# A change to a kernel

A Trainium2 kernel in raw Bass. Each change is traced through the code before it is run; then its result is given, and at the end why.

## The inputs

From the reference program:

~~~python
kernel_name = 'mk_vit_tower_d1_tok_img768_9ef5e4'
~~~

The reference program's inputs, by name, type and shape:

~~~text
x: float32 [4, 3, 224, 224]
L0_tok_p1_kqv_w: float32 [192, 27]
L0_tok_p1_kqv_b: float32 [192]
L0_tok_p1_proj_w: float32 [64, 64]
L0_tok_p1_proj_b: float32 [64]
L0_tok_p1_n1_g: float32 [27]
L0_tok_p1_n1_b: float32 [27]
L0_tok_p1_n2_g: float32 [64]
L0_tok_p1_n2_b: float32 [64]
L0_tok_p1_m1_w: float32 [64, 64]
L0_tok_p1_m1_b: float32 [64]
L0_tok_p1_m2_w: float32 [64, 64]
L0_tok_p1_m2_b: float32 [64]
L0_tok_p1_w: float32 [32, 64]
L0_tok_p2_kqv_w: float32 [192, 576]
L0_tok_p2_kqv_b: float32 [192]
L0_tok_p2_proj_w: float32 [64, 64]
L0_tok_p2_proj_b: float32 [64]
L0_tok_p2_n1_g: float32 [576]
L0_tok_p2_n1_b: float32 [576]
L0_tok_p2_n2_g: float32 [64]
L0_tok_p2_n2_b: float32 [64]
L0_tok_p2_m1_w: float32 [64, 64]
L0_tok_p2_m1_b: float32 [64]
L0_tok_p2_m2_w: float32 [64, 64]
L0_tok_p2_m2_b: float32 [64]
L0_tok_p2_w: float32 [32, 64]
L0_tok_proj_w: float32 [768, 576]
L0_tok_proj_b: float32 [768]
L0_attn_A: float32 [768, 16]
L0_attn_W_B: float32 [768, 16]
L0_attn_b_B: float32 [16]
L0_attn_W_C: float32 [768, 16]
L0_attn_b_C: float32 [16]
L0_attn_W_D: float32 [768, 1]
L0_attn_b_D: float32 [1]
L0_attn_p_Delta: float32 [768]
L0_ffn_enc_w: float32 [768, 64]
L0_ffn_enc_b: float32 [64]
L0_ffn_sw_w: float32 [64, 8]
L0_ffn_sw_b: float32 [8]
L0_ffn_w1: float32 [8, 768, 64]
L0_ffn_b1: float32 [8, 64]
L0_ffn_w2: float32 [8, 64, 768]
L0_ffn_b2: float32 [8, 768]
~~~

## The kernel

This version passes the check below. Parts that the changes do not touch are left out, as marked.

~~~python
from contextlib import ExitStack
import numpy as np
import concourse.bass as bass
from concourse import mybir
F32 = mybir.dt.float32
BF16 = mybir.dt.bfloat16
ALU = mybir.AluOpType
ACT = mybir.ActivationFunctionType
B = 4
IMG = 224
G = 4
F1 = 27
# ... lines 13 to 16 left out
T = 448
CH = 112
NCH = T // CH
U = 4
R1 = T // IMG
GROWS = IMG // G
# ... lines 23 to 39 left out
def performer1(nc, sem, x, w, c, t1):
    with ExitStack() as ctx:
        def sb(name, shape):
            return ctx.enter_context(nc.sbuf_tensor(name, shape, F32))
        ps = ctx.enter_context(nc.psum_tensor("ps1", [128, 8, 512], F32))
        def bank(k, n=T, rows=128):
            return ps[0:rows, k, 0:n]
        def pair(u):
# ... lines 48 to 52 left out
        def pair_banks(u):
            return ps[:, pair(u):pair(u) + 2, 0:T]
        half = (slice(0, 64), slice(64, 128))
        def at(n):
            return (0, 2, 5)[n % 3] if n < LEAD else 0
        def token_rows(n):
            return ps[0:CH, at(n):at(n) + 2, :].rearrange("p k (c n) -> p k c n", c=2)
        ident = sb("ident", [128, 128])
# ... lines 61 to 103 left out
        kp = sb("kp", [CH, 2, NCH, 128])
        ht = sb("ht", [CH, 2, NCH, 128])
# ... lines 106 to 113 left out
        loads = [(ident, c["ident"]), (bd32, c["bd32"]), (srep, c["srep"]), (cen1, c["cen1"]),
# ... lines 115 to 163 left out
        s_st = [sem("p1_out_stored_even"), sem("p1_out_stored_odd")]
# ... lines 165 to 170 left out
        def _(sp):
# ... lines 172 to 174 left out
            for quad in range(NU1 // U):
                b, j = divmod(quad, J1)
                after(sp, s_cen, U * (quad - 1))
                for g in range(G):
                    for ch in range(3):
                        row = GROWS * g + j * (R1 * U)
                        src = bass.AP(x.tensor, (b * 3 + ch) * (XROWS * XP) + row * XP,
                                      [[XP, 3], [1, 3], [1, R1 * U * XP]])
                        sp.dma_start(xt[32 * g + 9 * ch:32 * g + 9 * ch + 9, quad % 2, :],
                                     src).then_inc(s_x[quad % 2], 16)
        @block.gpsimd
        def _(pool):
# ... lines 187 to 190 left out
            for u in range(NU1):
                b, s = divmod(u, BU1)
                pool.wait_ge(s_ob, u + 1)
                for p in range(2):
                    for gl_ in range(2):
                        row = 1 + GROWS * (2 * p + gl_) + R1 * s
                        dst = bass.AP(t1.tensor, b * (E * T1ROWS * IMG) + row * IMG, [[T1ROWS * IMG, E], [1, T]])
                        pool.dma_start(dst, ob[64 * gl_:64 * gl_ + 64, u % 2, p, :]).then_inc(s_st[u % 2], 16)
            pool.wait_ge(s_zst, 16)
            for par in range(2):
                pool.wait_ge(s_st[par], 64 * (NU1 // 2))
        @block.tensor
        def _(pe):
# ... lines 204 to 220 left out
            def quadrants(u, weights, data):
                for p in range(2):
                    for r in range(2):
                        last = mm(ps[half[r ^ p], pair(u) + p, 0:T], weights[half[r], half[r]],
                                  data[half[r], p, :], start=True, stop=True)
                return last
            def centre(n):
# ... lines 228 to 232 left out
                mm(bank(at(n)), cen1[:, :], rows[:, :, 0:IMG], start=True, stop=True).then_inc(s_cen, 1)
            def variance(n):
                pe.wait_ge(s_sq, n + 1)
                mm(bank(at(n) + 1), mean27[:, :], sq[:, n % 2, :], start=True, stop=True).then_inc(s_var, 1)
            def k_form(n):
                pe.wait_ge(s_h, n + 1)
                mm(bank(at(n)), gkq[:, 0, :], h[:, n % HR, :], start=True, stop=True).then_inc(s_gk, 1)
            def tokens(n):
                pe.wait_ge(s_hu, n + 1)
                for ch in range(NCH):
                    cs = slice(ch * CH, ch * CH + CH)
                    o = ps[0:CH, at(n) + ch // 2, 256 * (ch % 2):256 * (ch % 2) + 256]
# ... lines 245 to 247 left out
            def keys(n):
# ... lines 249 to 251 left out
                for ch in range(NCH):
                    last = mm(bank(7, 128), kp[:, n % 2, ch, :], ht[:, n % 2, ch, :],
                              start=(n % BU1 == 0 and ch == 0), stop=(n % BU1 == BU1 - 1 and ch == NCH - 1))
# ... lines 255 to 276 left out
            def y_product(u):
# ... lines 278 to 282 left out
                for p in range(2):
                    mm(bank(pair(u) + p), myb[half[p], b % 2, p], qpn[half[p], u % 3, :], start=True, stop=False)
                for p in range(2):
                    last = mm(bank(pair(u) + p), wvyb[half[p], p], h[half[p], u % HR, :], start=False, stop=True)
# ... lines 287 to 368 left out
        def _(act):
# ... lines 370 to 373 left out
            def key_features(n):
                act.wait_ge(s_tok, n + 1)
                fn(kp[:, n % 2].rearrange("p (k c) n -> p k c n", k=2), token_rows(n)[:, :, :, 0:128],
# ... lines 377 to 383 left out
            def y_deviation(u):
                act.wait_ge(s_var2, u + 1)
                fn(rs2[:, u % 2, 0, :], bank(pair(u)), ACT.Ln, bias=eps64[:, :]).then_inc(s_ln2, 1)
                for r in range(2):
                    fn(rs2[half[1 - r], u % 2, 1, :], ps[half[r], pair(u) + 1, 0:T], ACT.Ln,
# ... lines 389 to 394 left out
            for n in range(SLOTS + 1):
# ... lines 396 to 398 left out
                if n < NU1:
                    act.wait_ge(s_cen, n + 1)
                    fn(sq[:, n % 2, :], bank(at(n)), ACT.Square).then_inc(s_sq, 1)
                    act.wait_ge(s_var, n + 1)
                    fn(rs[:, n % 2, :], bank(at(n) + 1), ACT.Ln, bias=eps1[:, :]).then_inc(s_ln, 1)
# ... lines 404 to 430 left out
        def _(dve):
# ... lines 432 to 434 left out
            def spread(a):
                return a.unsqueeze(1).to_broadcast([128, 2, 64])
# ... lines 437 to 460 left out
            cp(wki[:, 128:256], ident[:, :]).then_inc(s_prep, 1)
            for dst, lo in ((wki[:, 0:128].rearrange("p (g m) -> p g m", g=4), 0), (wwq[:, :, :], 32)):
                tt(dst, ps[:, 4, lo:lo + 32].unsqueeze(1).to_broadcast([128, 4, 32]),
# ... lines 464 to 468 left out
            def centred_scaled(n):
                dve.wait_ge(s_rs, n + 1)
                tt(h[:, n % HR, :], bank(at(n)), rs[:, n % 2, :], ALU.mult).then_inc(s_h, 1)
            def k_form(n):
                dve.wait_ge(s_gk, n + 1)
                tt(hu[:, n % 2, :], bank(at(n)), h[:, n % HR, :], ALU.mult).then_inc(s_hu, 1)
# ... lines 475 to 485 left out
            def out_sum(u):
                dve.wait_ge(s_o, u + 1)
                after(dve, s_st[u % 2], 64 * (u // 2))
# ... lines 489 to 548 left out
BP = BU // 2
NP = NU // 2
RV = BP + 6
RQ = RV // 2
# ... lines 553 to 560 left out
def performer2(nc, sem, w, c, t1, t2):
    with ExitStack() as ctx:
        def sb(name, shape):
            return ctx.enter_context(nc.sbuf_tensor(name, shape, F32))
        ps = ctx.enter_context(nc.psum_tensor("ps2", [128, 8, 512], F32))
        def bank(k, n=T, rows=128):
            return ps[0:rows, k, 0:n]
        half = (slice(0, 64), slice(64, 128))
        turned = ps[0:CH, 3:5, :].rearrange("p k (c n) -> p k c n", c=2)
# ... lines 570 to 573 left out
        ident = sb("ident2", [128, 128])
# ... lines 575 to 635 left out
        kp = sb("kp2", [128, T])
        vt = sb("vt2", [CH, NCH, 192])
        vp = sb("v_pairs", [128, RV, T])
# ... lines 639 to 645 left out
        loads = [(ident, c["ident"]), (ones576, c["ones576"]), (sqk, c["sqk"]), (dd64, c["dd64"]),
# ... lines 647 to 654 left out
        s_set = sem("p2_buffers_set")
# ... lines 656 to 663 left out
        s_st = sem("p2_statistics")
# ... lines 665 to 708 left out
        def _(sp):
# ... lines 710 to 733 left out
            sp.wait_ge(s_set, 3)
# ... lines 735 to 739 left out
            for own in half:
                sp.dma_start(wc[own, 1, :], wb[:, 2, :]).then_inc(s_wc, 16)
# ... lines 742 to 749 left out
        def _(pool):
            add = nc.gpsimd.tensor_tensor
            pool.memset(ob[0:64, 0, 0, 0:S2], 0.0).then_inc(s_zero, 1)
            pool.memset(xt[:, :, :, :], 0.0).then_inc(s_set, 1)
            pool.memset(x4[:, :, :, :], 0.0).then_inc(s_set, 1)
# ... lines 755 to 759 left out
            pool.sem_inc(s_set, 1)
# ... lines 761 to 769 left out
            for m in range(NU):
                n = m // 2
                pool.wait_ge(s_x[n % 3], 128 * (n // 3 + 1))
                after(pool, s_st, n - 1)
# ... lines 774 to 777 left out
        def _(pe):
# ... lines 779 to 807 left out
            def statistics(n):
# ... lines 809 to 817 left out
                last.then_inc(s_st, 1)
            def taps(n, o):
                cols = slice(64 * o, 64 * o + 64)
                for j in range(3):
                    for g in range(2):
                        mm(ps[half[g], o, 0:T], wa[:, j, cols],
                           xt[:, 2 * (n % 3) + g, 0:TR2, j:j + 2 * S2 - 1:2], start=(j == 0), stop=False)
                for g in range(2):
                    mm(ps[half[g], o, 0:T], wc[:, 0, cols], x4[:, 2 * (n % 3) + g, :, 0:2 * S2 - 1:2],
# ... lines 827 to 841 left out
                if n % BP == 1:
                    after(pe, s_yw, 3 * (n // BP))
                taps(n, 2)
                for g in range(2):
                    last = last_tap(n, 2, g, g)
                last.then_inc(s_v, 1)
            def logits(n):
                at = (half[1 - n % 2], half[n % 2])
                pe.wait_ge(s_kqn, n + 1)
                after(pe, s_kp, 2 * n)
                after(pe, s_kva, 2 * n)
                for o in range(2):
                    mm(ps[at[o], 5, 0:T], wf2[:, :], kq[:, o, :], start=True, stop=False)
                pe.wait_ge(s_kqs, 2 * (n + 1))
                for o in range(2):
                    last = mm(ps[at[o], 5, 0:T], sqk[:, :], kqs[:, o, :], start=False, stop=True)
                last.then_inc(s_lg, 1)
            def transposes(n):
                own = half[1 - n % 2]
# ... lines 861 to 872 stand in the diff
                for ch in range(NCH):
                    last = mm(ps[:, 5, 448:512], vt[:, ch, 0:128], vt[:, ch, 128:192],
                              start=(ch == 0), stop=(ch == NCH - 1))
                last.then_inc(s_kv, 1)
            def matrix(b):
                pe.wait_ge(s_mw, 2 * (b + 1))
                pe.wait_ge(s_vn, BP * (b + 1))
                mm(bank(2, 129), kvr[:, :, :].rearrange("p a m -> p (a m)"), rr[:, :], start=True, stop=False)
                mm(bank(2, 129), srep[:, :], rows[:, :], start=False, stop=True).then_inc(s_mp, 1)
            def quadrants(q, weights, data, start):
                for p in range(2):
                    for r in range(2):
                        last = mm(ps[half[r ^ p], quad_banks(q) + p, 0:T], weights[half[r], half[r]], data(p, r),
                                  start=start, stop=True)
                return last
            def from_q(q, weights):
                for p in range(2):
                    mm(bank(quad_banks(q) + p), weights[half[p], q // J2 % 2].rearrange("p a m -> p (a m)"),
                       qq[half[p], q % RQ, :], start=True, stop=False)
            def second(stage, q):
                b = q // J2
                at, u = 2 * q % RV, q % 2
# ... lines 895 to 902 left out
                if stage == 1:
                    pe.wait_ge(s_qn, q + 1)
                    from_q(q, ycw)
                    quadrants(q, c64bd, lambda p, r: vp[half[r], at + p, :], False).then_inc(s_yc, 1)
# ... lines 907 to 940 left out
        def _(act):
# ... lines 942 to 948 left out
            def features(n):
                b, i = divmod(n, BP)
                own, other = half[1 - n % 2], half[n % 2]
# ... lines 952 to 957 left out
                fn(kp[own, :], ps[own, 5, 0:T], ACT.Exp, bias=blq[own, n % 2:n % 2 + 1],
                   accum_out=ks[own, b % 2, i // 2:i // 2 + 1]).then_inc(s_kp, 1)
# ... lines 960 to 980 left out
            for n in range(LAST):
                u = n % 2
                if n < NP:
                    act.wait_ge(s_st, n + 1)
# ... lines 985 to 1012 left out
        def _(dve):
# ... lines 1014 to 1021 left out
            tt(wa[:, :, :], wa[:, :, :], ga[:, :].unsqueeze(2).to_broadcast([128, 3, 192]), ALU.mult).then_inc(s_pd, 1)
            tt(wb[:, :, :], wb[:, :, :], gb[:, :].unsqueeze(2).to_broadcast([64, 3, 192]), ALU.mult).then_inc(s_pd, 1)
# ... lines 1024 to 1026 left out
            cp(bvr[:, :], bv[:, :].to_broadcast([64, 128])).then_inc(s_pd, 1)
            dve.wait_ge(s_pd, 4)
            dve.wait_ge(s_pm, 2)
            tt(wa[:, :, :], wa[:, :, :], bank(4, 192).unsqueeze(1).to_broadcast([128, 3, 192]),
               ALU.subtract).then_inc(s_pd, 1)
            tt(wb[:, :, :], wb[:, :, :], bank(4, 192, 64).unsqueeze(1).to_broadcast([64, 3, 192]),
# ... lines 1033 to 1044 left out
            def operands(b):
                dve.wait_ge(s_kva, 2 * BP * (b + 1))
                after(dve, s_mp, b)
                cp(kvr[:, :, :], kvacc[:, b % 2, :].unsqueeze(1).to_broadcast([128, 4, 32])).then_inc(s_mw, 1)
# ... lines 1049 to 1052 left out
            def weights(b):
                dve.wait_ge(s_mp, b + 1)
                ts(kps[:, b % 2:b % 2 + 1], ps[:, 2, 128:129], 1.0 / M, None, ALU.mult).then_inc(s_kps, 1)
                for dst, lo, mask in ((ycw, 64, pm2s), (yw, 0, pm2)):
                    nc.vector.scalar_tensor_tensor(dst[:, b % 2], ps[:, 2, lo:lo + 64].unsqueeze(1)
                                                   .to_broadcast([128, 2, 64]), 1.0 / M, mask[:, :, :], ALU.mult,
# ... lines 1059 to 1061 left out
            def second(stage, q):
# ... lines 1063 to 1080 left out
                if stage == 4:
                    at = 2 * q % RV
                    dve.wait_ge(s_o, q + 1)
                    after(dve, s_t2[u], 64 * (q // 2))
                    nc.vector.scalar_tensor_tensor(ob[:, u], both(q), bo[:, :], vp[:, at:at + 2, :], ALU.add,
                                                   ALU.add).then_inc(s_ob, 1)
            for n in range(LAST):
# ... lines 1088 to 1099 left out
                if n < NP:
# ... lines 1101 to 1104 left out
                    tt(kq[:, :, :], ps[:, 0:2, 0:T], rs[:, u:u + 1, :].to_broadcast([128, 2, T]),
# ... lines 1106 to 1112 left out
                if n < NP:
                    dve.wait_ge(s_v, n + 1)
                    if n >= RV:
                        dve.wait_ge(s_ob, (n - RV) // 2 + 1)
                    tt(vp[:, n % RV, :], bank(2), rs[:, u, :], ALU.mult).then_inc(s_vn, 1)
# ... lines 1118 to 1122 left out
                    after(dve, s_mw, 2 * (b - 1))
                    for g in range(2):
                        kv = ps[half[g], 5, 448 + 32 * g:480 + 32 * g]
                        if r == 0:
                            cp(kvacc[half[g], b % 2, :], kv).then_inc(s_kva, 1)
                        else:
                            dve.wait_ge(s_kva, 2 * (n - 1))
                            tt(kvacc[half[g], b % 2, :], kvacc[half[g], b % 2, :], kv, ALU.add).then_inc(s_kva, 1)
S3 = S2 // 2
L = S3 * S3
TR3 = T // S3
J3 = S3 // TR3
D = 768
DC = D // 128
N = 16
Q = N // 4
NX = 8
NR = 64
MT = NX * NR // 128
# ... lines 1142 to 1147 stand in the diff
CAP = 30.0
def others(n):
    i, k = divmod(n, STEPS)
    return i * (STEPS - len(OWN)) + sum(j not in OWN for j in range(k + 1))
def owned(n):
    return n + 1 - others(n)
def tail(nc, sem, w, c, t2, w1c, xd, dd, bcd, out):
    with ExitStack() as ctx:
        def sb(name, shape, dt=F32):
            return ctx.enter_context(nc.sbuf_tensor(name, shape, dt))
        ps = ctx.enter_context(nc.psum_tensor("ps3", [128, 8, 512], F32))
        def bank(k, n=T, rows=slice(0, 128)):
# ... lines 1160 to 1189 stand in the diff
        wv = sb("w1_or_w2", [128, MT * D])
        b1 = sb("b1", [128, MT])
        dg = sb("dg3", [128, 4 * STEPS, 32])
        x3 = sb("x3", [128, TR3 + 1, S2 + 2])
        h = sb("h3", [128, 3, DC, T])
        sq = sb("sq3", [128, 3, T])
        rs1 = sb("rs1", [128, T])
        rs2 = sb("rs2t", [128, T])
# ... lines 1198 to 1208 stand in the diff
        m1 = sb("mx8", [CH, NCH])
        m2 = sb("my8", [CH, NCH])
        sm = sb("sm8", [CH, NCH])
        gm = sb("gm", [128, MT, T])
        ot = sb("ot", [CH, 2, D])
        ai, sel32, encb, wm = gm[:, 0, 0:4 * STEPS], gm[:, 1, 0:32], gm[:, 2, 0:CH], gm[:, 3, 0:6]
        few, up = slice(64, 64 + FEW), slice(64, 128)
        wpj = wpb[0:64, :].rearrange("p (j d) -> p j d", d=D)
        sel8 = wpb[few, 0:MT * 128].rearrange("p (m d) -> p m d", d=128)
        b2 = wpb[few, MT * 128:MT * 128 + D]
        rest = MT * 128 + D
        oh8 = wpb[few, rest:rest + T]
        xe = wpb[up, rest + T:rest + 2 * T]
        sw = wpb[up, rest + 2 * T:rest + 2 * T + NX]
        w1 = wv[:, :].rearrange("p (c m) -> p c m", c=DC)
        w2 = wv[:, :].rearrange("p (m d) -> p m d", d=D)
        br, cr = slice(0, N), slice(32, 32 + N)
        loads = [(ident[:, :], c["ident"]), (jm[:, :], c["jm768"]), (sel32[:, :], c["sel32"]),
                 (sel8, c["sel8"]), (desc[:, :, :], c["desc"]), (eps[:, :], c["eps64"]), (e8[:, :], c["e8"]),
                 (cap[:, :], c["cap"]), (wpa[:, :, :], w["wpa"]), (wpj, w["wpb"]), (pbias[:, :], w["pbias"]),
                 (wbc[:, :, :], w["wbc"]), (wz[:, :, :], w["wz"]), (bbc[:, :], w["bbc"]), (pd[:, :], w["pd"]),
                 (bd[:, :], w["bd"]), (aa[:, :], w["aa"]), (enc[:, :, :], w["enc"]), (encb[up, :], w["encb"]),
# ... lines 1231 to 1233 left out
        s_set = sem("t_buffers_set")
# ... lines 1235 to 1274 left out
        s_st = sem("t_last_states_kept")
# ... lines 1276 to 1309 left out
        def _(sp):
# ... lines 1311 to 1325 left out
                sp.wait_ge(s_hw, DC * (i + 1))
                store(h[:, i % 3], xd, i, s_xst, s_xr)
            def store_delta(i):
                sp.wait_ge(s_dl, DC * (i + 1))
                store(dl, dd, i, s_dst, s_dr)
            def store_bc(i):
                sp.wait_ge(s_bcs, 2 * (i + 1))
                for q in range(Q):
                    after(sp, s_lb[q], 16 * (i - 1))
                    after(sp, s_lc[q], 16 * (i - 1))
                sp.dma_start(bcd[i % 2, 0], bcs[br, :]).then_inc(s_bst, 16)
                sp.dma_start(bcd[i % 2, 1], bcs[cr, :]).then_inc(s_bst, 16)
            def spread(i, dc):
                if i == UNITS:
                    return
                if dc == 0:
                    sp.wait_ge(s_xst, 64 * (i + 1))
                    sp.wait_ge(s_dst, 64 * (i + 1))
                read = STEPS * i + Q * (dc - 1)
# ... lines 1345 to 1351 stand in the diff
                             bass.AP(dd.tensor, at, src)).then_inc(s_dr[dc % 2], 16)
            def spread_row(dst, i, which, q):
                return sp.dma_start(dst, bass.AP(bcd.tensor, ((i % 2) * 2 + which) * (N * T) + 4 * q * T,
                                                 [[0, 32], [T, 4], [1, T]]))
            def spread_b(i, q):
                if i < UNITS:
                    sp.wait_ge(s_bst, 32 * (i + 1))
                    after(sp, s_v, STEPS * (i - 1) + STEPS - Q + q + 1)
                    spread_row(bt[:, q, :], i, 0, q).then_inc(s_lb[q], 16)
            def spread_c(i, q):
                if i < UNITS:
                    for own in (True, False):
                        k = max((k for k in range(q, STEPS, Q) if (k in OWN) == own), default=None)
                        if i >= 1 and k is not None:
                            n = STEPS * (i - 1) + k
                            sp.wait_ge(s_cv if own else s_cm, 2 * owned(n) if own else others(n))
                    spread_row(ct[:, q, :], i, 1, q).then_inc(s_lc[q], 16)
# ... lines 1369 to 1375 stand in the diff
            sp.wait_ge(s_w1c, 16)
            load_x(1)
            store_h(0)
            store_bc(0)
            for q in range(Q):
                spread_b(0, q)
                spread_c(0, q)
            store_delta(0)
            spread(0, 0)
            for i in range(UNITS):
                for k in range(STEPS):
                    if k % 4 == 0 and k < STEPS - 4:
                        spread(i, k // 4 + 1)
                    if i >= 1 and k == 0:
                        spread_b(i, 3)
                    if i >= 1 and k < 3:
                        spread_c(i, k + 1)
                    if k == 1 and i >= 2:
                        sp.wait_ge(s_o, 2 * NCH * (i - 1))
# ... lines 1395 to 1405 left out
                        store_delta(i + 1)
                    if k == 20:
                        spread(i + 1, 0)
                    if k > 20:
                        spread_b(i + 1, k - 21)
                    if k == 23:
                        spread_c(i + 1, 0)
            sp.wait_ge(s_o, 2 * NCH * (UNITS - 1))
            sp.dma_start(w1, w1c).then_inc(s_wv, 16)
            sp.wait_ge(s_hm, MT * UNITS)
            sp.dma_start(w2, w["w2"]).then_inc(s_wv, 16)
        @block.gpsimd
        def _(pool):
            tt = nc.gpsimd.tensor_tensor
            def weigh_in(i, k):
                dc, q = divmod(k, Q)
                if dc == 0:
                    pool.wait_ge(s_lb[q], 16 * (i + 1))
                if q == 0:
# ... lines 1425 to 1431 stand in the diff
                if dc == 0:
                    pool.wait_ge(s_lc[q], 16 * (i + 1))
                if k in OWN:
# ... lines 1435 to 1447 stand in the diff
               ai[:, :].unsqueeze(2).to_broadcast([128, 4 * STEPS, 32]), ALU.mult).then_inc(s_dgm, 1)
            for i in range(UNITS):
                for k in range(STEPS):
                    weigh_in(i, k)
                    if k >= 2:
                        weigh_out(i, k - 2)
                    elif i >= 1:
                        weigh_out(i - 1, STEPS - 2 + k)
            for k in range(STEPS - 2, STEPS):
                weigh_out(UNITS - 1, k)
        @block.tensor
        def _(pe):
            mm = nc.tensor.matmul
            def squares_sum(i, ln, into, chunks):
                for dc in chunks:
                    pe.wait_ge(s_sq[ln], DC * i + dc + 1)
                    mm(into, jm[:, :], sq[:, dc % 3, :], start=(dc == 0), stop=(dc == DC - 1)).then_inc(s_var[ln], 1)
            def over_chunks(into, weights, i):
                for dc in range(DC):
# ... lines 1467 to 1474 left out
            def front(i, k):
                if P_PJ <= k < P_PJ + DC:
                    dc = k - P_PJ
                    cols = slice(128 * dc, 128 * dc + 128)
# ... lines 1479 to 1483 left out
                    taps(bank(BF), lambda j: wpa[:, j, cols], lambda j: wpj[:, j, cols])
# ... lines 1485 to 1487 left out
                if k == P_VAR[0]:
                    pe.wait_ge(s_mu, i + 1)
                    squares_sum(i, 0, bank(BF), range(0, 3))
                if k == P_VAR[1]:
                    squares_sum(i, 0, bank(BF), range(3, DC))
                if k == P_Z:
                    pe.wait_ge(s_ln[0], i + 1)
                    over_chunks(bank(BF), lambda dc: wz[:, dc, :], i).then_inc(s_z, 1)
                if k == P_BC:
                    after(pe, s_he, MT * (i - 1))
                    over_chunks(ps[0:48, BS, 0:T], lambda dc: wbc[:, dc, :], i).then_inc(s_bc, 1)
            def step(i, k):
                dc, q = divmod(k, Q)
                n = STEPS * i + k
                if q == 0:
                    after(pe, s_hy, DC * i + dc)
                if k in OWN:
                    pe.wait_ge(s_cv, 2 * owned(n))
# ... lines 1506 to 1512 stand in the diff
                    mm(bank(YB), ident[:, :], h[:, i % 3, dc, :], start=False, stop=True).then_inc(s_hs, 1)
            def mlp(i, k):
                if k == P_SQ[0]:
                    after(pe, s_oa, 2 * NCH * i)
                    pe.wait_ge(s_bcs, 2 * min(i + 2, UNITS))
                    squares_sum(i, 1, bank(BS), range(0, 3))
                if k == P_MEAN:
                    pe.wait_ge(s_hy, DC * (i + 1))
                    over_chunks(bank(BX), lambda dc: jm[:, :], i).then_inc(s_mean, 1)
                if k == P_SQ[1]:
                    squares_sum(i, 1, bank(BS), range(3, DC))
                if k == P_ENC:
                    pe.wait_ge(s_ms, i + 1)
                    over_chunks(ps[up, BX, 0:T], lambda dc: enc[:, dc, :], i).then_inc(s_en, 1)
                if P_IN <= k < P_IN + MT:
                    m = k - P_IN
                    if m == 0:
                        pe.wait_ge(s_wv, 16 * (2 * i + 1))
# ... lines 1531 to 1534 left out
                if k == P_LOG:
                    pe.wait_ge(s_xe, i + 1)
                    for ch in range(NCH):
                        at = NX * ch
                        last = mm(ps[0:CH, BX, at:at + NX], xe[:, ch * CH:ch * CH + CH], sw, start=True, stop=True)
                    last.then_inc(s_lgp, 1)
                if k == P_TURN:
                    pe.wait_ge(s_r, ROUTE * (i + 1))
                    for ch in range(NCH):
                        last = mm(ps[few, BX, ch * CH:ch * CH + CH], eq[:, ch, :], ident[0:CH, 0:CH],
# ... lines 1545 to 1557 left out
                for o in range(2 * NCH):
                    if P_OUT[o] != k:
                        continue
                    ch, half = divmod(o, 2)
                    cs, lo = slice(ch * CH, ch * CH + CH), half * (D // 2)
# ... lines 1563 to 1565 left out
                    if o >= 2:
                        pe.wait_ge(s_oa, 2 * NCH * i + o - 1)
                    into = ps[0:CH, pair_bank(o), :]
# ... lines 1569 to 1571 left out
                    for j in range(DC // 2):
                        last = mm(into[:, 128 * j:128 * j + 128], h[:, i % 3, half * (DC // 2) + j, cs],
                                  ident[:, :], start=False, stop=(j == DC // 2 - 1))
# ... lines 1575 to 1578 left out
            mm(ps[0:CH, YB, 0:NX], encb[up, :], sw, start=True, stop=True).then_inc(s_pm, 1)
# ... lines 1580 to 1601 left out
        def _(act):
# ... lines 1603 to 1612 left out
            def front(i, k):
                dc = k - A_HW
                if 0 <= dc < DC:
                    act.wait_ge(s_pj, (DC + 1) * i + dc + 1)
                    if dc == 0:
                        after(act, s_o, 2 * NCH * (i - 2))
                    fn(h[:, i % 3, dc, :], bank(BF), ACT.Identity, bias=pbias[:, dc:dc + 1]).then_inc(s_hw, 1)
                if k == A_MU:
                    act.wait_ge(s_pj, (DC + 1) * (i + 1))
                    fn(means(i), ps[few, BF, 0:T], ACT.Identity, bias=mub[few, :]).then_inc(s_mu, 1)
# ... lines 1623 to 1627 left out
                if k == A_RS:
                    act.wait_ge(s_var[0], DC * (i + 1))
                    after(act, s_bcs, 2 * i)
                    fn(rs1[:, :], bank(BF), ACT.Ln, bias=eps[:, :]).then_inc(s_ln[0], 1)
                    act.wait_ge(s_ln[0], i + 1)
                    fn(rs1[:, :], rs1[:, :], ACT.Exp, scale=-0.5).then_inc(s_rs[0], 1)
                for half in range(2):
                    if k == A_MX[half]:
                        act.wait_ge(s_zs, i + 1)
                        after(act, s_dst, 64 * i)
                        for dc in range(3 * half, 3 * half + 3):
                            fn(dl[:, dc, :], bank(BF), ACT.Relu, scale=-1.0, bias=pc[:, dc:dc + 1]).then_inc(s_mx, 1)
                for half in range(2):
                    if k == A_SP[half]:
                        part = dl[:, 3 * half:3 * half + 3, :]
                        act.wait_ge(s_mx, DC * i + 3 * half + 3)
                        fn(part, part, ACT.Exp, scale=-1.0, bias=cap[:, :]).then_inc(s_ea, 1)
                        act.wait_ge(s_ea, 2 * i + half + 1)
                        fn(part, part, ACT.Ln, bias=1.0).then_inc(s_l1, 1)
            def keep_states(i, k):
                n = STEPS * i + k
# ... lines 1649 to 1655 stand in the diff
                    return
# ... lines 1657 to 1663 stand in the diff
                if k in OWN:
                    act.wait_ge(s_cv, 2 * owned(n) + pair - 1)
                    at = 4 * k + 2 * pair
                    fn(st[:, at:at + 2], decays(pair)[:, :, T - 1], ACT.Copy).then_inc(s_sv, 1)
                    act.wait_ge(s_sv, 2 * owned(n) + pair - 1)
                else:
                    act.wait_ge(s_sc, 2 * others(n) + pair - 1)
            def add_to_h(i, dc):
                act.wait_ge(s_hs, DC * i + dc + 1)
                if dc == 0:
                    act.wait_ge(s_xst, 64 * (i + 1))
                fn(h[:, i % 3, dc, :], bank(YB), ACT.Copy).then_inc(s_hy, 1)
            def step(i, k):
                dc, q = divmod(k, Q)
                n = STEPS * i + k
                if q == 0:
                    act.wait_ge(s_dr[dc % 2], 16 * ((DC // 2) * i + dc // 2 + 1))
                for g in range(4):
                    if g % 2 == 0 and n > 0:
                        free_pair(n - 1, g // 2)
                    fn(decay(g), dr[:, dc % 2, g, :], ACT.Exp,
                       scale=aa[:, 4 * k + g:4 * k + g + 1]).then_inc(s_a, 1)
            def mlp(i, k):
# ... lines 1687 to 1695 left out
                if k == A_RS2:
                    act.wait_ge(s_vr, i + 1)
                    fn(rs2[:, :], bank(BS), ACT.Ln, bias=eps[:, :]).then_inc(s_ln[1], 1)
                    act.wait_ge(s_ln[1], i + 1)
                    fn(rs2[:, :], rs2[:, :], ACT.Exp, scale=-0.5).then_inc(s_rs[1], 1)
                if k == A_EX:
                    act.wait_ge(s_r, ROUTE * i + 3)
                    fn(ex[:, :, :], ps[0:CH, BX, 0:NCH * NX].rearrange("p (h e) -> p h e", e=NX),
                       ACT.Exp).then_inc(s_rx, 1)
                if k == A_GL:
                    for m in range(MT):
                        act.wait_ge(s_he, MT * i + m + 1)
                        fn(gm[:, m, :], gm[:, m, :], ACT.Gelu, bias=b1[:, m:m + 1]).then_inc(s_gl, 1)
                    act.preload_act_table_set(BOTH)
                for o in range(2 * NCH):
                    if A_OUT[o] != k:
                        continue
                    ch, half = divmod(o, 2)
                    act.wait_ge(s_o, 2 * NCH * i + o + 1)
                    if half == 0:
                        after(act, s_out[ch % 2], 16 * (2 * i + ch // 2))
                    fn(ot[:, ch % 2, half * (D // 2):(half + 1) * (D // 2)], ps[0:CH, pair_bank(o), 0:D // 2],
                       ACT.Copy).then_inc(s_oa, 1)
                    if half == 1:
                        act.wait_ge(s_oa, 2 * NCH * i + o + 1)
                        dst = bass.AP(out.tensor, b * (L * D) + s * (T * D) + ch * CH * D, [[D, CH], [1, D]])
                        act.dma_start(dst, ot[:, ch % 2, :]).then_inc(s_out[ch % 2], 16)
# ... lines 1723 to 1729 stand in the diff
            for i in range(UNITS + 1):
                for k in range(TAIL if i == UNITS else STEPS):
                    if i >= 1 and k == 3:
                        add_to_h(i - 1, DC - 1)
                    if i < UNITS and k >= 7 and k % 4 == 3:
                        add_to_h(i, k // 4 - 1)
                    if i < UNITS:
                        start_states(i, k)
                        step(i, k)
                    if i >= 1 and k == 0:
                        keep_states(i - 1, STEPS - 1)
                    elif i < UNITS and k > 0:
                        keep_states(i, k - 1)
                    if i >= 2 and k + STEPS < TAIL:
                        mlp(i - 2, k + STEPS)
                    if i >= 1:
                        mlp(i - 1, k)
                    if i + 1 < UNITS:
                        front(i + 1, k)
# ... lines 1749 to 1751 left out
        def _(dve):
# ... lines 1753 to 1756 left out
            def over(a2):
                return a2.unsqueeze(2).to_broadcast([CH, NCH, NX])
            def front(i, k):
# ... lines 1760 to 1762 left out
                    tt(bank(BF), bank(BF), rs1[:, :], ALU.mult).then_inc(s_zs, 1)
                if k == V_BC:
                    dve.wait_ge(s_rs[0], i + 1)
                    dve.wait_ge(s_bc, i + 1)
                    after(dve, s_bst, 32 * i)
                    rows = ps[0:48, BS, 0:T]
                    tt(rows, rows, rs1[0:48, :], ALU.mult).then_inc(s_bn, 1)
                    dve.wait_ge(s_bn, i + 1)
                    stt(bcs[br, :], ps[br, BS, 0:T], bbc[br, :], rs1[br, :], ALU.add, ALU.mult).then_inc(s_bcs, 1)
                    ts(bcs[cr, :], ps[cr, BS, 0:T], bbc[cr, :], None, ALU.add).then_inc(s_bcs, 1)
                for half in range(2):
                    if k == V_DL[half]:
                        dve.wait_ge(s_mx, DC * (i + 1))
                        dve.wait_ge(s_l1, 2 * i + half + 1)
                        for dc in range(3 * half, 3 * half + 3):
                            stt(dl[:, dc, :], bank(BF), pd[:, dc:dc + 1], dl[:, dc, :], ALU.add,
                                ALU.max).then_inc(s_dl, 1)
            def weigh(i, k, g):
                n = STEPS * i + k
# ... lines 1782 to 1796 stand in the diff
                first = i % J3 == 0
                if not first:
# ... lines 1799 to 1811 stand in the diff
                    weigh(i, k, 2 * pair)
                    weigh(i, k, 2 * pair + 1)
                    if k in OWN:
                        own_scan(i, k, pair)
                    else:
                        scan(i, k, pair)
            def mlp(i, k):
                if k == V_VAR:
                    dve.wait_ge(s_ms, i + 1)
                    dve.wait_ge(s_var[1], DC * (i + 1))
                    tt(bank(BS), bank(BS), rs2[:, :], ALU.subtract).then_inc(s_vr, 1)
                if k == V_ENC:
                    dve.wait_ge(s_rs[1], i + 1)
                    dve.wait_ge(s_en, i + 1)
                    after(dve, s_lgp, i)
                    tt(xe, ps[up, BX, 0:T], rs2[up, :], ALU.mult).then_inc(s_xe, 1)
                if V_IN <= k < V_IN + MT:
                    m = k - V_IN
                    dve.wait_ge(s_hm, MT * i + m + 1)
                    if m == 0:
                        after(dve, s_o, 2 * NCH * i)
                    tt(gm[:, m, :], bank(BS), rs2[:, :], ALU.mult).then_inc(s_he, 1)
                lg = ps[0:CH, BX, 0:NCH * NX].rearrange("p (h e) -> p h e", e=NX)
                hit = ps[0:CH, BX, NCH * NX:2 * NCH * NX].rearrange("p (h e) -> p h e", e=NX)
# ... lines 1836 to 1853 left out
                    after(dve, s_tr, i)
                    tt(eq[:, :, 0:NX], hit, over(sm[:, :]), ALU.mult).then_inc(s_r, 1)
                if k == V_OH:
                    dve.wait_ge(s_tr, i + 1)
                    dve.wait_ge(s_mu, i + 1)
                    after(dve, s_o, 2 * NCH * i)
                    tt(oh8, ps[few, BX, 0:T], means(i), ALU.add).then_inc(s_oh, 1)
                for m in range(MT):
                    if V_MASK[m] != k:
                        continue
                    dve.wait_ge(s_gl, MT * i + m + 1)
                    dve.wait_ge(s_mk, MT * i + m + 1)
                    tt(gm[:, m, :], gm[:, m, :], bank(pair_bank(m)), ALU.mult).then_inc(s_gm, 1)
            dve.sem_inc(s_in, 1)
            dve.wait_ge(s_w, 16 * len(loads))
            nc.vector.reciprocal(ai[:, :], aa[:, :]).then_inc(s_pd, 1)
            ts(pd[:, :], pd[:, :], bd[:, :], None, ALU.add).then_inc(s_pd, 1)
            dve.wait_ge(s_pd, 2)
            ts(pc[:, :], pd[:, :], -1.0, CAP, ALU.mult, ALU.add).then_inc(s_pd, 1)
# ... lines 1873 to 1879 stand in the diff
            dve.wait_ge(s_pd, 7)
            tt(wpa[:, :, :], wpa[:, :, :], wma[:, :, NX:NX + 1].to_broadcast([128, 3, D]), ALU.subtract).then_inc(s_pd, 1)
            tt(wpj, wpj, wmb[:, :, NX:NX + 1].to_broadcast([64, 3, D]), ALU.subtract).then_inc(s_pd, 1)
            dve.wait_ge(s_pm, 1)
            nc.vector.reduce_sum(pm[:, :], bank(BF, DC), mybir.AxisListType.X).then_inc(s_pd, 1)
            dve.wait_ge(s_pd, 10)
            ts(pbias[:, :], pbias[:, :], pm[:, :], None, ALU.subtract).then_inc(s_pd, 1)
            tt(mub[:, :], pm[:, :], e8[:, :], ALU.mult).then_inc(s_pd, 1)
            dve.wait_ge(s_pm, 2)
            for ch in range(NCH):
                last = tt(swb[:, ch, :], swb[:, ch, :], ps[0:CH, YB, 0:NX], ALU.add)
            last.then_inc(s_pd, 1)
            dve.wait_ge(s_pm, 3)
            tt(enc[:, :, :], enc[:, :, :], bank(BX, NR).unsqueeze(1).to_broadcast([128, DC, NR]),
               ALU.subtract).then_inc(s_pd, 1)
            dve.wait_ge(s_pm, 4)
            for half in range(2):
                own = slice(3 * half, 3 * half + 3)
                tt(w1[:, own, :], w1[:, own, :], bank(BS, NX * NR).unsqueeze(1).to_broadcast([128, 3, NX * NR]),
# ... lines 1899 to 1929 left out
def shape_constants():
    f = np.float32
    c = {}
    c["ident"] = np.eye(128, dtype=f)
# ... lines 1934 to 1943 left out
    pm = np.zeros((128, 2, 2, 64), f)
    for g in range(G):
        pm[32 * g:32 * g + 32, g // 2, g % 2] = 1
    c["pmask"] = pm
# ... lines 1948 to 1964 left out
    c["e8"] = (np.arange(128) == 64 + NX).astype(f)[:, None]
    c["cap"] = np.full((128, 1), CAP, f)
    c["desc"] = np.tile(np.arange(NX, 0, -1, dtype=f), (CH, NCH, 1))
# ... lines 1968 to 1972 left out
def layouts(a):
# ... lines 1974 to 1991 left out
    for name in ("m1", "m2"):
        bd = np.zeros((128, 128), f)
        bd[:64, :64] = bd[64:, 64:] = t[f"p1_{name}_w"].T
        w[f"{name}bd1"] = bd
# ... lines 1996 to 2005 left out
    for name in ("m1", "m2"):
        bd = np.zeros((128, 128), f)
        bd[:64, :64] = bd[64:, 64:] = t[f"p2_{name}_w"].T
        w[f"{name}bd2"] = bd
# ... lines 2010 to 2018 left out
    w["bbc"] = np.concatenate([s["b_B"], np.zeros(32 - N, f), s["b_C"], np.zeros(80, f)])[:, None]
    w["pd"] = chunks(s["p_Delta"])
    w["bd"] = np.tile(s["b_D"], 128)[:, None]
    w["aa"] = s["A"].reshape(DC, 4, 32, Q, 4).transpose(2, 4, 0, 3, 1).reshape(128, 4 * STEPS)
    r = {k[len("L0_ffn_"):]: v for k, v in a.items() if k.startswith("L0_ffn_")}
    w["enc"], w["encb"] = chunks(r["enc_w"]), np.repeat(r["enc_b"][:, None], CH, 1)
    w["sw"], w["swb"] = r["sw_w"], np.tile(r["sw_b"], (CH, NCH, 1))
# ... lines 2026 to 2045 left out
~~~

## The check

Each version is built for the chip and then run in the instruction-level simulator with its race detector on. The run must end, and the outputs must be finite and agree with the reference within bounds. A version can fail by a data race, a semaphore race, a deadlock, NaN or inf, wrong values, a read of memory that it has not written, or a refusal by the build. The simulator fills memory that was never written with NaN and refuses most reads of bytes that still belong to an earlier tile. The race detector takes semaphore waits and drains, with what follows from them, as order. Queue order serves between TensorE's matmuls and transposes, except in the row-tile case below; on another engine it does not order a compute instruction's write after an earlier compute instruction's read, whatever the distance. It also counts as data races, when nothing orders them, two engines on one PSUM bank and 32-partition quadrant, reads included; two matmuls from different row tiles of one tiling mode into one bank and quadrant; and two Pool instructions in which different Q7 cores both read or both write the same 16 partitions, the cores being counted from each operand's start partition. A wait on an engine's compute instruction covers its earlier compute instructions. Most reads of SBUF or PSUM bytes last written under another tensor's name are refused, padding included.

## Change 1, to the kernel above

~~~diff
--- before.py
+++ after.py
@@ -861,12 +861,15 @@
                 pe.wait_ge(s_vn, n + 1)
                 if n + 1 < NP:
                     pe.wait_ge(s_va, n + 2)
+                for ch in range(NCH):
+                    cols = slice(ch * CH, ch * CH + CH)
+                    at = 256 * (ch % 2)
+                    mm(ps[0:CH, 3 + ch // 2, at:at + 128], vp[:, n % RV, cols], ident[:, :], start=True, stop=True)
                 pe.wait_ge(s_kp, 2 * (n + 1))
                 for ch in range(NCH):
                     cols = slice(ch * CH, ch * CH + CH)
-                    o = ps[0:CH, 3 + ch // 2, 256 * (ch % 2):256 * (ch % 2) + 192]
-                    mm(o[:, 0:128], vp[:, n % RV, cols], ident[:, :], start=True, stop=True)
-                    last = mm(o[:, 128:192], kp[own, cols], ident[own, own], start=True, stop=True)
+                    at = 256 * (ch % 2) + 128
+                    last = mm(ps[0:CH, 3 + ch // 2, at:at + 64], kp[own, cols], ident[own, own], start=True, stop=True)
                 last.then_inc(s_tr, 1)
             def keys_values(n):
                 pe.wait_ge(s_vt, n + 1)
@@ -1142,6 +1145,7 @@
 STEPS = Q * DC
 UNITS = B * J3
 RING = 6
+GW = T + 4
 AR, YB, BS, BX, BF = 4, 4, 5, 6, 7
 OWN = ()
 FEW = NX + 1
@@ -1160,30 +1164,31 @@
             return ps[rows, k, 0:n]
         flat = ps[:, :, :].rearrange("p k n -> p (k n)")
         def decay(g):
-            at = g // 2 * 1024 + g % 2 * (T + 1)
-            return flat[:, at + 1:at + T + 1]
+            at = g // 2 * 1024 + g % 2 * GW
+            return flat[:, at + 2:at + T + 2]
         def decays(pair):
-            row = flat[:, 1024 * pair:1024 * pair + 2 * T + 2]
-            return row.rearrange("p (g t) -> p g t", g=2)[:, :, 1:T + 1]
+            row = flat[:, 1024 * pair:1024 * pair + 2 * GW]
+            return row.rearrange("p (g t) -> p g t", g=2)[:, :, 2:T + 2]
         ident = sb("ident3", [128, 128])
         jm = sb("jm768", [128, 128])
         desc = sb("desc", [CH, NCH, NX])
-        eps = sb("eps3", [128, 1])
-        e8 = sb("e8", [128, 1])
-        cap = sb("cap", [128, 1])
+        small = sb("small3", [128, 8])
+        eps = small[:, 0:1]
+        e8 = small[:, 1:2]
+        cap = small[:, 2:3]
         wpa = sb("wpa", [128, 3, D])
         wpb = sb("wpb", [128, 3 * D])
         wma = sb("wma", [128, 3, FEW])
         wmb = sb("wmb", [64, 3, FEW])
         pbias = sb("pbias", [128, DC])
-        pm = sb("pm", [128, 1])
-        mub = sb("mub", [128, 1])
+        pm = small[:, 3:4]
+        mub = small[:, 4:5]
         wbc = sb("wbc", [128, DC, 48])
         wz = sb("wz", [128, DC, 128])
-        bbc = sb("bbc", [128, 1])
+        bbc = small[:, 5:6]
         pd = sb("pd", [128, DC])
         pc = sb("pc", [128, DC])
-        bd = sb("bd", [128, 1])
+        bd = small[:, 6:7]
         aa = sb("aa", [128, 4 * STEPS])
         enc = sb("enc", [128, DC, NR])
         swb = sb("swb", [CH, NCH, NX])
@@ -1198,11 +1203,11 @@
         bcs = sb("bcs", [128, T])
         dl = sb("dl", [128, DC, T])
         mu = sb("mu", [128, 2, T])
-        xr = sb("xr", [128, 2, 4 * T + 1])
+        xr = sb("xr", [128, 8 * T + 2])[:, 2:].rearrange("p (a t) -> p a t", a=2)
         dr = sb("dr", [128, 2, 4, T])
         bt = sb("bt", [128, Q, T])
         ct = sb("ct", [128, Q, T])
-        v = sb("v3", [128, RING, 4, T + 1])
+        v = sb("v3", [128, RING, 4, GW])
         st = sb("st3", [128, 4 * STEPS])
         ex = sb("ex", [CH, NCH, NX])
         eq = sb("eq", [CH, NCH, FEW])
@@ -1345,7 +1350,7 @@
                 at = ((i % 2) * DC + dc) * (128 * T)
                 src = [[4 * T, 32], [0, 4], [1, 4 * T]]
                 after(sp, s_v, read)
-                sp.dma_start(xr[:, dc % 2, 1:],
+                sp.dma_start(xr[:, dc % 2, :],
                              bass.AP(xd.tensor, at, src)).then_inc(s_xr[dc % 2], 16)
                 after(sp, s_a, 4 * read)
                 sp.dma_start(dr[:, dc % 2, :, :].rearrange("p i t -> p (i t)"),
@@ -1369,7 +1374,7 @@
             for dst, src in loads:
                 sp.dma_start(dst, src).then_inc(s_w, 16)
             sp.dma_start(w1, w["w1"]).then_inc(s_wv, 16)
-            sp.wait_ge(s_set, 6)
+            sp.wait_ge(s_set, 8)
             load_x(0)
             sp.wait_ge(s_pd, 16)
             sp.dma_start(w1c, w1).then_inc(s_w1c, 16)
@@ -1425,7 +1430,7 @@
                     pool.wait_ge(s_xr[dc % 2], 16 * ((DC // 2) * i + dc // 2 + 1))
                 n = STEPS * i + k
                 after(pool, s_ns, n + 1 - RING)
-                tt(v[:, n % RING, :, 1:T + 1], xr[:, dc % 2, 1:].rearrange("p (i t) -> p i t", i=4), bt[:, q:q + 1, :].to_broadcast([128, 4, T]),
+                tt(v[:, n % RING, :, 2:T + 2], xr[:, dc % 2, :].rearrange("p (i t) -> p i t", i=4), bt[:, q:q + 1, :].to_broadcast([128, 4, T]),
                    ALU.mult).then_inc(s_v, 1)
             def weigh_out(i, k):
                 dc, q = divmod(k, Q)
@@ -1435,13 +1440,15 @@
                     return
                 n = STEPS * i + k
                 pool.wait_ge(s_st, others(n))
-                tt(v[:, n % RING, :, 1:T + 1], v[:, n % RING, :, 1:T + 1], ct[:, q:q + 1, :].to_broadcast([128, 4, T]),
+                tt(v[:, n % RING, :, 2:T + 2], v[:, n % RING, :, 2:T + 2], ct[:, q:q + 1, :].to_broadcast([128, 4, T]),
                    ALU.mult).then_inc(s_cm, 1)
             pool.memset(x3[:, :, :], 0.0).then_inc(s_set, 1)
             pool.memset(st[:, :], 0.0).then_inc(s_set, 1)
             pool.memset(eq[:, :, :], 0.0).then_inc(s_set, 1)
             pool.memset(wma[:, :, :], 0.0).then_inc(s_set, 1)
             pool.memset(wmb[:, :, :], 0.0).then_inc(s_set, 1)
+            pool.memset(v[:, :, :, T + 2:GW], 0.0).then_inc(s_set, 1)
+            pool.memset(v[:, :, :, 0:1], 0.0).then_inc(s_set, 1)
             pool.wait_ge(s_w, 16 * len(loads))
             pool.wait_ge(s_pd, 1)
             tt(dg[:, :, :], sel32[:, :].unsqueeze(1).to_broadcast([128, 4 * STEPS, 32]),
@@ -1506,7 +1513,7 @@
                 else:
                     pe.wait_ge(s_cm, others(n))
                 for g in range(4):
-                    last = mm(ps[32 * g:32 * g + 32, YB, 0:T], dg[:, 4 * k + g, :], v[:, n % RING, g, 1:T + 1],
+                    last = mm(ps[32 * g:32 * g + 32, YB, 0:T], dg[:, 4 * k + g, :], v[:, n % RING, g, 2:T + 2],
                               start=(q == 0), stop=False)
                 last.then_inc(s_ns, 1)
                 if q == Q - 1:
@@ -1649,7 +1656,7 @@
                 if k in OWN:
                     return
                 act.wait_ge(s_sc, 2 * others(n))
-                fn(st[:, 4 * k:4 * k + 4], v[:, n % RING, :, T], ACT.Copy).then_inc(s_st, 1)
+                fn(st[:, 4 * k:4 * k + 4], v[:, n % RING, :, T + 1], ACT.Copy).then_inc(s_st, 1)
             def start_states(i, k):
                 n = STEPS * i + k
                 if k in OWN:
@@ -1657,7 +1664,7 @@
                 after(act, s_ns, n + 1 - RING)
                 if i >= 1:
                     act.wait_ge(s_st, others(n - STEPS))
-                fn(v[:, n % RING, :, 0], st[:, 4 * k:4 * k + 4], ACT.Copy,
+                fn(v[:, n % RING, :, 1], st[:, 4 * k:4 * k + 4], ACT.Copy,
                    scale=0.0 if i % J3 == 0 else 1.0).then_inc(s_s0, 1)
             def free_pair(n, pair):
                 i, k = divmod(n, STEPS)
@@ -1723,7 +1730,7 @@
             act.sem_inc(s_in, 1)
             act.wait_ge(s_w, 16 * len(loads))
             act.wait_ge(s_pd, 16)
-            act.wait_ge(s_set, 6)
+            act.wait_ge(s_set, 8)
             act.preload_act_table_set(BOTH)
             for k in range(STEPS):
                 front(0, k)
@@ -1782,15 +1789,15 @@
                 if g == 0:
                     dve.wait_ge(s_v, n + 1)
                 dve.wait_ge(s_a, 4 * n + g // 2 * 2 + 2)
-                row = v[:, n % RING, g, 1:T + 1]
+                row = v[:, n % RING, g, 2:T + 2]
                 stt(row, decay(g), aa[:, 4 * k + g:4 * k + g + 1], row, ALU.subtract, ALU.mult).then_inc(s_wt, 1)
             def scan(i, k, pair):
                 n = STEPS * i + k
-                row = v[:, n % RING, 2 * pair:2 * pair + 2, :].rearrange("p g t -> p (g t)")
+                row = v[:, n % RING, 2 * pair:2 * pair + 2, :].rearrange("p g t -> p (g t)")[:, 1:GW + T + 2]
                 if pair == 0:
                     dve.wait_ge(s_s0, others(n))
                 dve.wait_ge(s_wt, 4 * n + 2 * pair + 2)
-                nc.vector.tensor_tensor_scan(row, flat[:, 1024 * pair:1024 * pair + 2 * T + 2], row, 0.0, ALU.mult,
+                nc.vector.tensor_tensor_scan(row, flat[:, 1024 * pair + 1:1024 * pair + GW + T + 2], row, 0.0, ALU.mult,
                                              ALU.add).then_inc(s_sc, 1)
             def own_scan(i, k, pair):
                 n = STEPS * i + k
@@ -1799,13 +1806,13 @@
                     dve.wait_ge(s_sv, 2 * owned(n - STEPS) + pair - 1)
                 for g in range(2 * pair, 2 * pair + 2):
                     dve.wait_ge(s_wt, 4 * n + g + 1)
-                    nc.vector.tensor_tensor_scan(decay(g), decay(g), v[:, n % RING, g, 1:T + 1],
+                    nc.vector.tensor_tensor_scan(decay(g), decay(g), v[:, n % RING, g, 2:T + 2],
                                                  0.0 if first else st[:, 4 * k + g:4 * k + g + 1], ALU.mult,
                                                  ALU.add).then_inc(s_sp, 1)
                 if k // Q == 0 and pair == 0:
                     dve.wait_ge(s_lc[k % Q], 16 * (i + 1))
                 dve.wait_ge(s_sp, 4 * owned(n) + 2 * pair - 2)
-                tt(v[:, n % RING, 2 * pair:2 * pair + 2, 1:T + 1], decays(pair),
+                tt(v[:, n % RING, 2 * pair:2 * pair + 2, 2:T + 2], decays(pair),
                    ct[:, k % Q:k % Q + 1, :].to_broadcast([128, 2, T]), ALU.mult).then_inc(s_cv, 1)
             def step(i, k):
                 for pair in range(2):
@@ -1873,7 +1880,7 @@
             nc.vector.reduce_sum(wm[:, 0:3], wpa[:, :, :], mybir.AxisListType.X).then_inc(s_pd, 1)
             nc.vector.reduce_sum(wm[0:64, 3:6], wpj, mybir.AxisListType.X).then_inc(s_pd, 1)
             nc.vector.memset(ps[:, 0:AR, :], 0.0).then_inc(s_set, 1)
-            dve.wait_ge(s_set, 6)
+            dve.wait_ge(s_set, 8)
             dve.wait_ge(s_pd, 5)
             ts(wma[:, :, NX], wm[:, 0:3], 1.0 / D, None, ALU.mult).then_inc(s_pd, 1)
             ts(wmb[:, :, NX], wm[0:64, 3:6], 1.0 / D, None, ALU.mult).then_inc(s_pd, 1)
~~~

### Trace

1. Hunks in order, without judgement.
- `transposes`: the four `vp` transposes (banks 3 and 4) move ahead of the `s_kp` wait; the `kp` ones stay behind it.
- `GW = T + 4` = 452 is new.
- `decay`, `decays`: PSUM row pitch 449 becomes 452, data offset 1 becomes 2.
- Seven [128, 1] tensors become columns 0 to 6 of `small3`.
- `xr`: [128, 2, 1793] becomes a view from column 2 of [128, 3586]. `v`: row 449 becomes 452.
- `spread`, `weigh_in`, `weigh_out`, PE `step`, `keep_states`, `start_states`, `weigh`, `scan`, `own_scan`: indices shifted.
- Two Pool memsets on `v` pads; `s_set` waits go from 6 to 8 on SP, ACT and DVE.

2. Transposes, shapes. CH = 112, NCH = 4. For ch = 0..3 the banks are 3, 3, 4, 4 and `at` is 0, 256, 0, 256. The `vp` output is columns `at:at + 128`; the `kp` output is `at + 128` to `at + 192`. The old code used `o[:, 0:128]` and `o[:, 128:192]` from the same base, so the bytes agree. Every matmul has `start=True, stop=True`. A later start in the bank clears bits, not data (the Trainium skill's PSUM page), and nothing accumulates there, so the regrouping keeps the values.

3. Could the early `vp` transposes of n overwrite `turned` while n-1 is still being copied to `vt`? The old `s_kp >= 2 * (n + 1)` came from `features(n)`, which follows `logits(n)`; so `logits(n)` is ahead of `transposes(n)` on PE, or the passing code would hang. `logits(n)` has `after(pe, s_kva, 2 * n)`. For n = 1 that is `s_kva >= 2`: DVE has read the product of `keys_values(0)`, which waited `pe.wait_ge(s_vt, n + 1)`, that is 1. So the copies of n-1 are finished before `transposes(n)`. The same holds at n = 5 with 10. Closed by the `s_kva` wait in `logits`.

4. Other users of banks 3 and 4: `pe.wait_ge(s_va, n + 2)` still stands ahead of the moved matmuls, and for the last n the previous trip waited for `s_va` n + 1. The body of `statistics` and `quad_banks` are left out; the printed lines show no other reader that only `s_kp` held off. The operand `vp[:, n % RV]` is guarded by `s_vn >= n + 1`, also still ahead. `kp` is read only after `s_kp`. The single `s_tr` increment is on the last matmul, and a wait on it covers earlier ones.

5. Row tiles: the `kp` matmuls use the 64 rows `own`, one half for a given n. The other half follows at n + 1, after `s_tr`, the copy, `s_vt` and the PE wait. The moved `vp` matmuls use all 128 rows, another tiling mode. No pair in one mode meets unordered.

6. PSUM geometry in the tail. Pair base 1024 * pair; `decay(0)` is columns 2..449, `decay(1)` starts at 452 + 2 = 454 and ends at 901. Twice `GW` is 904, below 1024, so pair 0 stays in banks 0 and 1, pair 1 in banks 2 and 3. `decays` yields [128, 2, 448] at the same places. The columns 0, 1 and 450..453 keep the zero of `nc.vector.memset(ps[:, 0:AR, :], 0.0)`, as ACT writes only the decays.

7. `scan` by hand. Row slice `[1:GW + T + 2]` = 1..901, 901 elements; the flat slice `+ 1` to `+ GW + T + 2` is also 901. Column 1: decay 0, `v` holds the start state, so the running value becomes it. Columns 2..449: recurrence. Columns 450, 451 and 452: decay 0 plus pad. Column 453: decay 0 plus the start state of the second row, which is its column 1 (452 + 1). Columns 454..901: recurrence. A finite pad suffices, since 453 multiplies by 0; a NaN there would spread.

8. Who writes the pads? `v[:, :, :, T + 2:GW]` covers columns 450 and 451 of each row, and `v[:, :, :, 0:1]` covers column 0, which is 452 for the second row. Both cover all 6 slots. Column 1 comes from `start_states` on all four rows, `s_s0`. Columns 2..449 come from `weigh_in`. Nothing read by the scan is unwritten. The scan in place writes 0 back to 450..452, so the next use of the slot sees 0 again.

9. Is the pad read ordered after the memset, and after the previous in-place scan? First use: `dve.wait_ge(s_set, 8)` precedes all scans on DVE. Reuse, n = 6 against n = 0: the scan waits `s_s0 >= others(6)`; `start_states(6)` waits `after(act, s_ns, n + 1 - RING)` = 1; PE gave it after `s_cm`, Pool gave that after `s_st`, and ACT gave that after `s_sc >= 2 * others(0)` = 2. A middle trip, n = 30, needs `s_ns >= 25`, the finish of n = 24, the same slot. A chain of waits orders DVE against itself.

10. Count of `s_set`: Pool now gives x3, st, eq, wma, wmb and two pads, seven; DVE gives the PSUM memset, eight. All three printed tail waits are 8. Does any incrementer stand behind such a wait? The Pool memsets come before `pool.wait_ge(s_w, ...)`, and the DVE memset is before its own wait. No cycle. Pool memsets start at partition 0, so each core stays in its own 16 partitions, and the pad bytes are disjoint from the `2:T + 2` products.

11. Shifted readers: the last state is `T + 1` = 449, the last data column; PE reads `2:T + 2`, 448 wide; `weigh` and `weigh_out` match. Pair freeing in `free_pair` still waits `s_sc`. `OWN = ()`, so `own_scan` is never run.

12. `xr`: 8 * 448 + 2 = 3586 columns; the view from 2 is 3584 = 2 * 1792. `xr[:, dc % 2, :]` takes the DMA of 4T = 1792 per partition and is read as i = 4 by 448. The two leading columns are neither written nor read. The waits on `s_v` and `s_xr` are unchanged.

13. `small3`: columns 0, 1, 2, 5, 6 come from `loads`; 3 and 4 (`pm`, `mub`) from DVE. Each column is written and read under `small3`, and slices such as `mub[few, :]` and `bbc[br, :]` remain [P, 1] operands. Column 7 is unread. The bytes do not overlap.

14. Space, in fp32 words per partition (S2 = 112, TR3 = 8): `ident` to `swb` 6544; `wv` 3072, `b1` 4, `dg` 3072, `x3` 9 * 114 = 1026, `h` 8064, `sq` 1344, `rs1` and `rs2` 896, giving 24022. Then 448 + 2688 + 896 + 3586 + 3584 + 1792 + 1792 + 10848 + 96 + 32 + 36 = 25798, giving 49820. Then 12 + 1792 + 1536, giving 53160 words = 212640 bytes. The skill's usable figure of about 208 KiB is 212992. If each tensor were rounded to 32 bytes, 48 words are added: 212832, still below that figure. Under the same rounding the old layout is 212736, as seven small tensors took 224 bytes. Growth is 96 bytes. Anything the builder reserves besides is not printed; the margin is thin.

15. Weighing: no fault is found. The riskiest new access is the scan's read of pad columns 450..452, closed by the two memsets with `dve.wait_ge(s_set, 8)`; next is the early `vp` transpose, closed by `s_kva` in `logits`. What remains is the thin space margin and left-out users of banks 3 and 4. The forecast is a pass.

Verdict before the run: it passes the check (chance of passing: 86 in 100).

### Result

The version passed the check. It also gave the right result on a Trainium2 chip.

## Why change 1 passed

A near version read memory that it had not written, or went out of bounds:

~~~text
RuntimeError: Attempt to read data for sbuf tensor v3 (id: 163) accessed memory that's potentially conflicting with
  - q_quads (line 564, 
~~~

From that version to this one:

~~~diff
--- before.py
+++ after.py
@@ -1375,5 +1375,5 @@
                 sp.dma_start(dst, src).then_inc(s_w, 16)
             sp.dma_start(w1, w["w1"]).then_inc(s_wv, 16)
-            sp.wait_ge(s_set, 7)
+            sp.wait_ge(s_set, 8)
             load_x(0)
             sp.wait_ge(s_pd, 16)
@@ -1449,4 +1449,5 @@
             pool.memset(wmb[:, :, :], 0.0).then_inc(s_set, 1)
             pool.memset(v[:, :, :, T + 2:GW], 0.0).then_inc(s_set, 1)
+            pool.memset(v[:, :, :, 0:1], 0.0).then_inc(s_set, 1)
             pool.wait_ge(s_w, 16 * len(loads))
             pool.wait_ge(s_pd, 1)
@@ -1730,5 +1731,5 @@
             act.wait_ge(s_w, 16 * len(loads))
             act.wait_ge(s_pd, 16)
-            act.wait_ge(s_set, 7)
+            act.wait_ge(s_set, 8)
             act.preload_act_table_set(BOTH)
             for k in range(STEPS):
@@ -1880,5 +1881,5 @@
             nc.vector.reduce_sum(wm[0:64, 3:6], wpj, mybir.AxisListType.X).then_inc(s_pd, 1)
             nc.vector.memset(ps[:, 0:AR, :], 0.0).then_inc(s_set, 1)
-            dve.wait_ge(s_set, 7)
+            dve.wait_ge(s_set, 8)
             dve.wait_ge(s_pd, 5)
             ts(wma[:, :, NX], wm[:, 0:3], 1.0 / D, None, ALU.mult).then_inc(s_pd, 1)
~~~

The riskiest place is the new padding inside each `v` row. `GW = T + 4` is 452, and `scan` flattens two rows and takes `[:, 1:GW + T + 2]`, columns 1 to 901. Columns 450 and 451 are the first row's tail pad and 452 is the second row's column 0. `weigh_in` writes only `2:T + 2` and `start_states` only column 1, so before the first scan in a slot, which itself writes zeros back there, nothing but memsets writes those three.

Two Pool memsets do it: `v[:, :, :, T + 2:GW]` and `v[:, :, :, 0:1]`. `dve.wait_ge(s_set, 8)` counts seven Pool memsets and the DVE one, so every scan follows both. PSUM is zero at 450 to 453, so the carry is cut and column 453 takes the second row's start state.

The near version lacked the column 0 memset and waited for 7. Its scan is the only printed read of that column. The message names `v3` bytes still belonging to `q_quads`; it names neither the column nor the instruction, but the memset of column 0 is the only write that the repair adds, and the scan reads that column at 452. The deciding rule is the check's: most reads of SBUF or PSUM bytes last written under another tensor's name are refused, padding included. The kernel before the change had 449-wide rows, where column 0 held the state and no pad existed.

The trace in hindsight. The forecast was right. Steps 7 and 8 decided it: step 7 listed columns 450, 451 and 452 as read by the scan, and step 8 found a memset for each, including that column 0 "is 452 for the second row". Step 9 ordered those memsets before the scans. 

The count of eight, the 901 elements, and the 212640 and 212832 bytes all recount. Steps 3 and 4 rested partly on left-out lines: the order of the PE loop, who increments `s_vt`, and other users of banks 3 and 4. The pass settles those and the thin space margin for this version; the chip run gave the right result too.

To carry over. When rows of a buffer are widened and a scan runs flat across two of them, list every column in the flat range and find the write, under that tensor's name, that comes before the first read, including the leading pad of the second row.
